# A change to a kernel

A Trainium2 kernel in raw Bass. Each change is traced through the code before it is run; then its result is given, and at the end why.

## The inputs

From the reference program:

~~~python
kernel_name = 'mk_decoder_preln_d1_seqx_r4_41ae4d'
~~~

The reference program's inputs, by name, type and shape:

~~~text
x: float32 [8, 512, 256]
ctx_1024: float32 [8, 64, 256]
mask_SxS2_ik1: int32 [512, 64]
L0_attn_w_q: float32 [16, 64, 256]
L0_attn_w_k: float32 [16, 64, 256]
L0_attn_w_v: float32 [16, 64, 256]
L0_attn_w_o: float32 [1024, 256]
L0_xattn_Wq: float32 [256, 256]
L0_xattn_bq: float32 [256]
L0_xattn_Wk: float32 [256, 256]
L0_xattn_bk: float32 [256]
L0_xattn_Wv: float32 [256, 256]
L0_xattn_bv: float32 [256]
L0_ffn_w1_w: float32 [1024, 256]
L0_ffn_w1_s: float32 [1024]
L0_ffn_w2_w: float32 [1024, 256]
L0_ffn_w2_s: float32 [1024]
L0_ffn_h1_w: float32 [1024, 1024]
L0_ffn_h1_s: float32 [1024]
L0_ffn_h2_w: float32 [1024, 1024]
L0_ffn_h2_s: float32 [1024]
L0_ffn_w3_w: float32 [256, 1024]
L0_ffn_w3_s: float32 [256]
~~~

## The kernel

This version passes the check below. Parts that the changes do not touch are left out, as marked.

~~~python
import concourse.bass as bass
from concourse import mybir
from contextlib import ExitStack
B, T, C, H = 8, 512, 256, 16
NT = 4
NEG = -1e30
EPS = 1e-5
NG, NP = B * H, B * H // 2
FIRST_BYTE = 16512
class Waits:
    def __init__(self, e):
        self.e, self.at = e, {}
    def wait_ge(self, sem, n):
        if n > self.at.get(sem.name, 0):
            self.at[sem.name] = n
            self.e.wait_ge(sem, n)
# ... lines 17 to 180 left out
        if kind in ("ls", "lc", "rs", "ln0", "ln2", "tt2", "rows", "rows_high", "rows_low"):
# ... lines 182 to 187 left out
BY_BLOCK = 2
def later():
    ln = ("lsum", "lpow", "lnorm")
    def xs(b):
# ... lines 192 to 200 left out
    def also(b, at):
        n = b + 1
        out = []
        if n < B:
            first = 1 if b == 0 else 0
# ... lines 206 to 227 left out
    for b in range(B):
        if b == B - 1:
            o.append(("flag", 1))
        if b:
            for m in range(8):
                o += [(k, b, m) for k in ("g", "u", "silu", "hm")]
                if b == B - 1 and m == 2:
                    o += [("ft", 1), ("fm", 1)]
                if m:
                    o += [("hh", b, m - 1), ("hl", b, m - 1)]
                if b == B - 1 and m in (3, 5):
# ... lines 239 to 245 stand in the diff
            elif (b, m) == (0, 1):
                o += [("h", 0, 1)] + also(0, ("h", 1)) + [("gelu", 0, 1), ("hst", 0, 1), ("big", 16)]
            elif (b, m) == (0, 3):
                o += [("h", 0, 3), ("ft", 0), ("fm", 0), ("gelu", 0, 3), ("hst", 0, 3)] + also(0, ("h", 3))
            else:
                o += [(k, b, m) for k in ("h", "gelu", "hst")] + also(b, ("h", m))
            if b == 0 and m == 2:
                o.append(("flag", 0))
            if 0 < b < 6 and m < 2:
                o.append(("look", 2 * b - 2 + m))
# ... lines 256 to 278 stand in the diff
         for engine in BATCH}
for _engine in ORDER:
    ORDER[_engine] += later()
def counted(engine, *kinds):
    seq = [i for i in ORDER[engine] if i[0] in kinds]
    return {i[1:] if len(kinds) == 1 else i: n + 1 for n, i in enumerate(seq)}
def program(nc, A, out):
    RMAX = bass.bass_isa.ReduceOp.max
    f32, f32r, i32 = mybir.dt.float32, mybir.dt.float32r, mybir.dt.int32
    ACT, ALU, AX = mybir.ActivationFunctionType, mybir.AluOpType, mybir.AxisListType
    root = ExitStack()
    x1_d = nc.dram_tensor("x1_scratch", (B, T, C), f32, kind="Internal").ap()
# ... lines 291 to 296 stand in the diff
    x2_v = x2_d.rearrange("b (t p) c -> b p t c", p=128)
    out_v = out.rearrange("b (t p) c -> b p t c", p=128)
    def sem(name):
        return root.enter_context(nc.semaphore(name))
    def at(kb, name, shape, dt=f32):
        return nc.alloc_sbuf_tensor_at(name, shape, dt, offset=FIRST_BYTE + round(1024 * kb))
    psum = [root.enter_context(nc.psum_tensor(f"bank{i}", [128, 512], f32)) for i in range(8)]
    ident = at(0, "ident", [128, 128])
    half = at(0.5, "half", [128, NT])
    small = at(0.53125, "lnsmall", [128, NT, 9])
    stats = [at(0.6875 + 0.09375 * i, f"stats{i}", [128, 24]) for i in range(4)]
# ... lines 308 to 314 stand in the diff
    Wq = at(L, "Wq", [128, 2, 2, 1024], f32r)
    Wk = at(L + 16, "Wk", [128, 2, 2, 1024], f32r)
    Wv = at(L + 32, "Wv", [128, 2, 2, 1024], f32r)
    Vb = [at(L + k, f"V{i}", [128, NT, 4, 256], f32r) for i, k in enumerate((48, 148))]
    XTb = [at(L + 64 + 8 * i, f"XT{i}", [128, 2, 2, 512], f32r) for i in range(2)]
    xn = at(L + 80, "xn", [128, NT, 256])
# ... lines 321 to 330 left out
    w1 = at(L, "w1", [128, 2, 2, 1024], f32r)
    w2 = at(L + 16, "w2", [128, 2, 2, 1024], f32r)
# ... lines 333 to 337 left out
    mi = mneg[:, :].bitcast(i32)
    bvb = at(L + 46, "bvb", [128, 256])
    bqf = at(L + 47, "bqf", [128, 256])
    kT = at(L + 48, "kT", [128, 2, 2, 512], f32r)
# ... lines 342 to 348 stand in the diff
    qf = [at(L + 88 + 2 * i, f"qf{i}", [128, 512]) for i in range(2)]
    xs = [at(L + k, f"xs{i}", [128, NT, 256]) for i, k in enumerate((84, 118))]
    xns = at(L + 80, "xns0", [128, NT, 256])
# ... lines 352 to 354 left out
    pf = [at(L + 108 + 2 * i, f"pf{i}", [128, 4, 128]) for i in range(2)]
# ... lines 356 to 359 left out
    s3b = at(L + 117, "s3b", [128, 256])
    go = at(L + 122, "go", [128, 1024])
    hw = [at(L + k, f"hw{m}", [128, 2, 1024], f32r) for m, k in enumerate((148, 156, 128, 136, 164, 172, 180, 188))]
    Hb = [at(L + k, f"Hb{m}", [128, 2, 512], f32r) for m, k in enumerate((32, 36, 40, 48, 52, 56, 60, 144))]
# ... lines 364 to 369 stand in the diff
    s_x1st = [sem("s_x1st0"), sem("s_x1st1")]
    s_ald = [sem(f"s_ald{k}") for k in range(7)]
    s_x0 = sem("s_x0")
# ... lines 373 to 389 left out
    def part(w, i, c, a, b):
# ... lines 391 to 394 left out
    for name, W, scale, c, a, b, k in (
# ... lines 396 to 399 left out
        src = A[name].rearrange("p (k f) -> p k f", k=2)
        src = src[:, :, a:b] if c is None else src[:, c, a:b]
        t = stage[k].rearrange("p (k f) -> p k f", k=2) if c is None else stage[k][:, 0:b - a]
        apieces.append((src, part(W, 0, c, a, b), part(W, 1, c, a, b), scale, t, k))
    for c in range(2):
        cs = slice(c * 1024, c * 1024 + 1024)
        apieces.append((A["wo"][:, cs], flat(Wo, 0)[:, cs], flat(Wo, 1)[:, cs], 1.0, stage[5 + c], 5 + c))
    again = {7: 3, 8: 5, 9: 6}
# ... lines 408 to 419 stand in the diff
            use, turn = (turn % 8,), turn + 1
        else:
            continue
        banks[item] = [psum[k] for k in use]
        earlier[item] = [user[k] for k in use if user[k] is not None]
        for j, k in enumerate(use):
            user[k] = (item, j)
    bank = {item: b[0] for item, b in banks.items()}
    def read_done(item, j):
# ... lines 429 to 436 left out
        if kind in ("k", "q"):
# ... lines 438 to 454 left out
        if kind in ("xs", "xsr"):
# ... lines 456 to 465 left out
            return s_h, 8 * n + a[1] + 1
        if kind == "ft":
# ... lines 468 to 476 stand in the diff
        return banks[item]
    def keep_warm(e, out, n):
        for _ in range(n):
# ... lines 480 to 503 left out
    def pe_attention(e, w):
# ... lines 505 to 515 left out
        def rows(b, j):
# ... lines 517 to 522 left out
        def project(P, kind):
            b, fs = P // 8, slice(P % 8 * 128, P % 8 * 128 + 128)
            W, X = (Wk if kind == "k" else Wq), XTb[b % 2]
# ... lines 526 to 593 left out
        def copy(dst, src, scale=1.0):
            return e.activation(dst, src, ACT.Copy, scale=scale)
# ... lines 596 to 630 left out
        def minus(dst, a, b):
            return e.tensor_tensor(dst, a, b.bitcast(f32), ALU.subtract)
# ... lines 633 to 707 left out
            e.tensor_tensor_reduce(P_tile(P, i, a), banks["S", P, max(i, 1)][a][:, slice(*S_COLS[i])], cmask[:, 512 - n:512], -1.0, 3.0e38,
                                   ALU.add, ALU.min, stats[P % 4][:, k:k + 1]).then_inc(s_max, 1)
# ... lines 710 to 761 left out
    def sp_attention(e, w):
        def piece(j):
            src, hi, lo, scale, tile, k = apieces[j]
# ... lines 765 to 796 left out
    s_xtt, s_xtv, s_xts, s_xtd = sem("s_xtt"), sem("s_xtv"), sem("s_xts"), sem("s_xtd")
    s_xk, s_xkf, s_xkhi, s_xklo = sem("s_xk"), sem("s_xkf"), sem("s_xkhi"), sem("s_xklo")
    s_xf, s_xfhi, s_xflo = sem("s_xf"), sem("s_xfhi"), sem("s_xflo")
    s_bq, s_bqhi, s_bqlo, s_xc, s_xcf = sem("s_bq"), sem("s_bqhi"), sem("s_bqlo"), sem("s_xc"), sem("s_xcf")
    s_xv, s_xvf, s_xvhi, s_xvlo = sem("s_xv"), sem("s_xvf"), sem("s_xvhi"), sem("s_xvlo")
    s_xsc, s_xsT, s_xd = sem("s_xsc"), sem("s_xsT"), sem("s_xd")
    s_xS, s_xmask, s_xe, s_xr = sem("s_xS"), sem("s_xmask"), sem("s_xe"), sem("s_xr")
    s_xpT, s_xphi, s_xplo = sem("s_xpT"), sem("s_xphi"), sem("s_xplo")
    s_xo, s_xacc2, s_x2st = sem("s_xo"), sem("s_xacc2"), sem("s_x2st")
    s_gu, s_silu, s_h = sem("s_gu"), sem("s_silu"), sem("s_h")
    s_hhi, s_hlo = [sem("s_hhi0"), sem("s_hhi1")], sem("s_hlo")
# ... lines 808 to 818 stand in the diff
    halves = [rowtile[:, a:a + 512] for a in (0, 512)]
    wholes = {"A": (stA[:, :], 4), "B": (stB[:, :], 5), "F": (go[:, :], 6), "C": (stC[:, :], 7)}
    ct = A["ctxT"].rearrange("p k n -> p (k n)")
    for src, dst, cs, k in ((ct, ctr, 0, 0), (ct, ctr, 1, 1), (A["xwk"], XWk, 0, 0), (A["xwq"], XWq, 0, 1),
                            (A["xwv"], XWv, 0, 0)):
        c = slice(cs * 512, cs * 512 + 512)
        pieces.append((src[:, c], fl4(dst, 0)[:, c], fl4(dst, 1)[:, c], halves[k], k))
    for W, n, tiles in ((w1, "w1", "BA"), (w2, "w2", "BA")):
        for k in range(2):
            cs = slice(k * 1024, k * 1024 + 1024)
# ... lines 829 to 837 left out
    T_P0 = max(n for (P, _), n in T_at.items() if P == NP - 2)
    def split_done(js):
        for j in js:
            yield s_lo2, j + 1
# ... lines 842 to 857 stand in the diff
        return s_xtd, 64 * (b - BY_BLOCK + 1)
    def xt_rows(b, which, j):
        if b < BY_BLOCK:
            return bank["xt", b, which, j][:, :]
# ... lines 862 to 873 left out
        on = m in POOL_HI
        return s_hhi[0 if on else 1], (3 if on else 5) * b + len([i for i in range(m + 1) if (i in POOL_HI) == on])
    def pe_rest(e, w, steps):
        low = e.alloc_register("low_parts")
# ... lines 878 to 890 left out
        def hidden(out, src, m, ready, new=None, scores_of=0):
            for c in range(8):
                cs = slice(c * 128, c * 128 + 128)
                if c == 4 and scores_of:
                    scores_by_rows(scores_of)
                w.wait_ge(*ready(c))
                e.matmul(out[:, :], hw[m][:, 0, cs], src(0, c), start=c == 0, stop=False)
                if c < 7:
                    e.matmul(out[:, :], hw[m][:, 0, cs], src(1, c), start=False, stop=False)
            if new is not None:
                look_up(new)
            with e.If_ne(low, 0):
                for c in range(8):
                    e.matmul(out[:, :], hw[m][:, 1, c * 128:c * 128 + 128], src(0, c), start=False, stop=False)
            return e.matmul(out[:, :], hw[m][:, 0, 896:1024], src(1, 7), start=False, stop=True)
        for item in ORDER["PE"]:
# ... lines 907 to 1000 left out
            elif kind in ("g", "u"):
# ... lines 1002 to 1004 left out
                W, js = (w1, W1) if kind == "g" else (w2, W2)
# ... lines 1006 to 1019 left out
                e.matmul(out[:, :], W[:, 0, 1, ms], XTs[:, 1, 1, :], start=False, stop=True).then_inc(s_gu, 1)
            elif kind == "h":
                b, m = a
                out, = claim(w, item)
                if b == 0:
                    for s in split_done((9 + m,)):
# ... lines 1026 to 1058 stand in the diff
        for item in ORDER["ACT"]:
            kind, *a = item
            if kind in steps:
                steps[kind](*a)
            elif kind == "fh":
                src, hi, lo, tile, k = pieces[a[0]]
# ... lines 1065 to 1067 left out
                copy(hi, tile).then_inc(s_hi2, 1)
            elif kind == "big":
                src, hi, lo, tile, k = pieces[a[0]]
                w.wait_ge(s_lo2, a[0] + 1)
                e.activation(tile, lo.bitcast(f32), ACT.Abs, accum_out=rmax[0][:, a[0] - 5:a[0] - 4]).then_inc(s_big, 1)
            elif kind == "xkh":
                w.wait_ge(s_xkf, a[0] + 1)
                w.wait_ge(s_av, 2 * (NP - 4))
                copy(kT[:, 0, a[0], :], qf[a[0]][:, :]).then_inc(s_xkhi, 1)
            elif kind == "xvh":
                w.wait_ge(s_xvf, a[0] + 1)
                w.wait_ge(s_S, 3 * NP)
                copy(vT[:, a[0], 0, :], qf[a[0] % 2][:, 0:256]).then_inc(s_xvhi, 1)
            elif kind == "xth":
# ... lines 1082 to 1084 left out
                elif which:
                    w.wait_ge(s_xtv, b - BY_BLOCK + 1)
# ... lines 1087 to 1141 left out
            elif kind == "silu":
# ... lines 1143 to 1155 left out
                e.activation(gt[n % 3][:, :], bank["g", b, m][:, :], ACT.Silu,
                             scale=s1c[:, 0, m:m + 1]).then_inc(s_silu, 1)
            elif kind == "hh" and a[1] not in POOL_HI:
# ... lines 1159 to 1161 left out
                if b:
                    w.wait_ge(s_hid, 8 * b)
# ... lines 1164 to 1169 left out
                copy(Hb[m][:, 0, :], gt[n % 3][:, :]).then_inc(s_hhi[1], 1)
            elif kind == "gelu":
                b, m = a
                n = 8 * b + m
                w.wait_ge(s_hid, n + 1)
                w.wait_ge(s_hst[n % 2], 16 * (n // 2))
                if n < 2:
                    for s in staged_done((13,)):
                        w.wait_ge(*s)
                e.activation(go_[n % 2], bank["h", b, m][:, :], ACT.Gelu, scale=s1c[:, 2, m:m + 1]).then_inc(s_gelu, 1)
            elif kind == "w3":
                w.wait_ge(s_wl3[a[0]], 16)
# ... lines 1182 to 1207 stand in the diff
        for item in ORDER["DVE"]:
            kind, *a = item
            if kind in steps:
                steps[kind](*a)
            elif kind == "fl":
                src, hi, lo, tile, k = pieces[a[0]]
                w.wait_ge(s_hi2, a[0] + 1)
                minus(lo, tile, hi).then_inc(s_lo2, 1)
            elif kind == "mask":
# ... lines 1217 to 1219 left out
                e.tensor_scalar(mneg[:, :], m01[:, :], 1.0, 1e9, ALU.subtract, ALU.mult).then_inc(s_m01, 1)
            elif kind == "bqa":
                w.wait_ge(s_v, NP)
                w.wait_ge(s_cld[2], 16)
                for m in range(2):
                    e.tensor_scalar(bqf[:, m * 128:m * 128 + 128], ident[:, :], 0.0, bqk[:, 0, m:m + 1], ALU.mult,
                                    ALU.add).then_inc(s_bq, 1)
# ... lines 1227 to 1348 left out
            elif kind == "xpl":
                b = a[0]
                w.wait_ge(s_xphi, b + 1)
                if b == 0:
                    minus(pT[:, 1, :], bank["xpt", 0][:, :], pT[:, 0, :]).then_inc(s_xplo, 1)
                else:
                    me = own[b % 2]
                    minus(pT[own[1 - b % 2], 1, :], bank["xpt", b][me, :], pT[me, 0, :]).then_inc(s_xplo, 1)
            elif kind == "xoa":
                b, tt = a
                w.wait_ge(s_xs[0], 16 * (b + 1))
                w.wait_ge(s_xo, 2 * b + tt + 1)
# ... lines 1361 to 1366 left out
            elif kind == "hm":
# ... lines 1368 to 1370 left out
                w.wait_ge(s_gu, 2 * n + 2)
                w.wait_ge(s_silu, n + 1)
                w.wait_ge(s_cld[3], 16)
                e.scalar_tensor_tensor(g[:, :], bank["u", b, m][:, :], s1c[:, 1, m:m + 1], g[:, :], ALU.mult,
                                       ALU.mult).then_inc(s_h, 1)
            elif kind == "hl":
                b, m = a
                g = gt[(8 * b + m) % 3]
                w.wait_ge(*hhi_at(b, m))
                minus(Hb[m][:, 1, :], g[:, :], Hb[m][:, 0, :]).then_inc(s_hlo, 1)
            elif kind == "flag":
# ... lines 1382 to 1388 stand in the diff
                e.tensor_reduce(flags[:, 2 * i:2 * i + 1], r, AX.X, ALU.max).then_inc(s_found, 1)
            elif kind == "fm":
                w.wait_ge(s_ft, FLAGS.index(a[0]) + 1)
                e.tensor_reduce(flags[0:1, 2 * a[0] + 1:2 * a[0] + 2], bank["ft", a[0]][0:1, 0:128], AX.X, ALU.max).then_inc(s_flag, 1)
            elif kind == "look":
                k = a[0]
                bits = stA[:, :].bitcast(i32)
                w.wait_ge(s_look, 16 * (k + 1))
                e.tensor_scalar(bits, bits, 0xFFF, None, ALU.bitwise_and).then_inc(s_and, 1)
                w.wait_ge(s_and, k + 1)
                e.tensor_reduce(rmax[1][:, k:k + 1], bits, AX.X, ALU.max, apply_absolute_value=True).then_inc(s_rest, 1)
            elif kind == "w3":
# ... lines 1401 to 1432 stand in the diff
            if kind in steps:
                steps[kind](*a)
            elif kind == "pz":
                w.wait_ge(s_T, T_P0)
                for i in range(2):
                    e.memset(pf[i][:, :, :], 0.0).then_inc(s_pz, 1)
# ... lines 1439 to 1442 left out
            elif kind == "hh" and a[1] in POOL_HI:
# ... lines 1444 to 1446 left out
                if b:
                    w.wait_ge(s_hid, 8 * b)
                else:
                    w.wait_ge(s_xv, 4)
                    w.wait_ge(s_xf, 2)
                    w.wait_ge(s_xc, 1)
# ... lines 1453 to 1466 stand in the diff
            if kind == "xload":
                b = a[0]
# ... lines 1469 to 1476 left out
                e.dma_start(xs[i][:, :, :], x1_v[b]).then_inc(s_xs[i], 16)
# ... lines 1478 to 1481 left out
            elif kind == "ld":
                src, hi, lo, tile, k = pieces[a[0]]
# ... lines 1484 to 1487 left out
                e.dma_start(tile, src).then_inc(s_ld2[k], 16)
            elif kind == "mb":
                w.wait_ge(s_v, NP)
                e.dma_start(mi, A["mask"]).then_inc(s_cld[0], 16)
                e.dma_start(bvb[:, :], A["bv"].broadcast_to([128, 256])).then_inc(s_cld[1], 16)
# ... lines 1493 to 1500 left out
            elif kind == "td":
# ... lines 1502 to 1507 left out
                w.wait_ge(s_xtt, 4 * (b - BY_BLOCK + 1))
                e.dma_start(xt_d[b].rearrange("q p f -> p q f"), xtt[:, :, :]).then_inc(s_xts, 16)
                w.wait_ge(s_xts, 16 * (b - BY_BLOCK + 1))
# ... lines 1511 to 1513 left out
            elif kind == "xst":
                w.wait_ge(s_xacc2, 2 * a[0] + 2)
                e.dma_start(x2_v[a[0]], xs[0][:, :, :]).then_inc(s_x2st, 16)
            elif kind == "hst":
# ... lines 1518 to 1520 left out
                e.dma_start(h_d[b, m], go_[n % 2]).then_inc(s_hst[n % 2], 16)
            elif kind == "lookld":
# ... lines 1523 to 1527 left out
                e.dma_start(stA[:, :], looks[k]).then_inc(s_look, 16)
            elif kind == "w3":
                k = a[0]
                if k == 0:
                    w.wait_ge(s_rest, len(looks))
                else:
# ... lines 1534 to 1571 stand in the diff
            w.wait_ge(s_hst[i], 16 * 4 * B)
    with nc.Block() as block:
        @block.sync
        def _(e):
# ... lines 1576 to 1579 left out
        def _(e):
# ... lines 1581 to 1583 left out
        def _(e):
# ... lines 1585 to 1587 left out
        def _(e):
# ... lines 1589 to 1591 left out
        def _(e):
# ... lines 1593 to 1600 left out
    I = {k: np.asarray(v) for k, v in inputs.items()}
# ... lines 1602 to 1637 left out
~~~

## The check

Each version is built for the chip and then run in the instruction-level simulator with its race detector on. The run must end, and the outputs must be finite and agree with the reference within bounds. A version can fail by a data race, a semaphore race, a deadlock, NaN or inf, wrong values, a read of memory that it has not written, or a refusal by the build. The simulator fills memory that was never written with NaN and refuses most reads of bytes that still belong to an earlier tile.

## Change 1, to the kernel above

~~~diff
--- before.py
+++ after.py
@@ -239,7 +239,7 @@
                     o.append(("w3", m // 2 - 1))
             o += [("hh", b, 7), ("hl", b, 7)] + also(b, ("w", 7))
         if b == B - 1:
-            o += [("gfetch", 0, m) for m in range(4)] + [("wfetch", 0), ("wfetch", 1)]
+            o += [("src", 0, r) for r in ("11", "12", "22")] + [("wld", 0), ("wld", 1), ("src", 0, "21"), ("xg", 0), ("xg", 1)]
         for m in range(8):
             if (b, m) == (0, 0):
                 o += [("h", 0, 0)] + also(0, ("h", 0)) + [("gelu", 0, 0), ("hst", 0, 0), ("big", 15)]
@@ -256,23 +256,63 @@
             if (0 < b < 6 and m == 0) or (b < 5 and m == 2):
                 o.append(("lookld", look))
                 look += 1
+            if 1 <= b <= 4:
+                j = 2 * b - 2 + m // 4
+                o.append((("sumld", "sums", "sumst", "sumlook")[m % 4], j))
             if b == B - 1:
-                if m:
-                    o.append(("wsplit", m - 1))
-                    if m < 7:
-                        o.append(("wfetch", m + 1))
-                if 0 < m < 5:
-                    o += [("gsplit", 0, 2 * m - 2), ("gsplit", 0, 2 * m - 1)]
-                if m < 4:
-                    o.append(("gfetch", 0, m + 4))
-    o += [("wsplit", 7), ("use", 1)]
-    for b in range(B):
-        o.append(("xg", b))
-        o += [("gh", b, m) for m in range(8)]
-        if b + 1 < B:
-            for m in range(8):
-                o += [("gfetch", b + 1, m), ("gsplit", b + 1, m)]
-        o.append(("gout", b))
+                if m < 5:
+                    o.append(("wld", m + 2))
+                if 1 < m < 6:
+                    o += [(k, 0, 0, m - 2) for k in ("oh", "ol")]
+                if m == 6:
+                    o += [("tsum", 0, j, k) for j in range(3) for k in range(4)]
+    o.append(("use", 1))
+    for p in range(B // 2):
+        o += pair(p)
+    return o
+PRODUCTS = 7
+QUARTER = {1: 0, 4: 1, 5: 2, 6: 3}
+def pair(p):
+    o = []
+    last = p == B // 2 - 1
+    def after(i, m):
+        if i == 0:
+            return [("s1", p, m)]
+        if i == 1:
+            return [("c11", p, m)]
+        return [(("u2", "u3", "c21", "c22", "c12")[i - 2], p, m)]
+    def split(q, m):
+        return [("ge", p, q, m)] * (q > 0) + [("Gh", p, q, m), ("Gl", p, q, m)]
+    for i in range(PRODUCTS):
+        new = (p, i + 1) if i < PRODUCTS - 1 else (p + 1, 0)
+        for m in range(4):
+            o.append(("prod", p, i, m))
+            if new[0] < B // 2:
+                o += [("oh", *new, m), ("ol", *new, m)]
+            if m:
+                o += after(i, m - 1)
+            if m > 1 and i in QUARTER:
+                o += split(QUARTER[i], m - 2)
+        o += after(i, 3)
+        if i in QUARTER:
+            o += split(QUARTER[i], 2) + split(QUARTER[i], 3)
+        if i == 0:
+            if p:
+                o += [("go", p - 1, 3), ("of", 2 * p - 1), ("xg", 2 * p + 1)]
+            o += [("tsum", p, 3, k) for k in range(4)]
+        if i == 2:
+            o.append(("go", p, 0))
+        if 2 <= i <= 5 and not last:
+            o.append(("src", p + 1, ("11", "12", "22", "21")[i - 2]))
+        if i == 5:
+            if not last:
+                o += [("tsum", p + 1, j, k) for j in range(3) for k in range(4)]
+            o += [("go", p, 1), ("of", 2 * p)]
+            if not last:
+                o.append(("xg", 2 * p + 2))
+    o.append(("go", p, 2))
+    if last:
+        o += [("go", p, 3), ("of", 2 * p + 1)]
     return o
 LOOP = range(6)
 ORDER = {engine: steps(HEAD[engine]) + [i for c in LOOP for i in batch(engine, c)] + steps(TAIL[engine])
@@ -291,6 +331,7 @@
     x2_d = nc.dram_tensor("x2_scratch", (B, T, C), f32, kind="Internal").ap()
     xt_d = nc.dram_tensor("xt_scratch", (B, 4, 128, 256), f32, kind="Internal").ap()
     xa_d = nc.dram_tensor("xa_scratch", (B, 4, 128, 256), f32, kind="Internal").ap()
+    ws_d = nc.dram_tensor("ws_scratch", (7, 128, 2048), f32, kind="Internal").ap()
     h_d = nc.dram_tensor("h_scratch", (B, 8, 128, T), f32, kind="Internal").ap()
     x_in = A["x"].rearrange("b (t p) c -> b p t c", p=128)
     x1_v = x1_d.rearrange("b (t p) c -> b p t c", p=128)
@@ -308,7 +349,7 @@
     sm = at(1.0625, "sm0", [128, NT, 9])
     st = at(1.21875, "st0", [128, 12])
     flags = at(1.28125, "flags", [128, 8])
-    rmax = [at(1.375 + 0.0625 * i, f"rmax{i}", [128, 16]) for i in range(2)]
+    rmax = [at(1.3125, "rmax0", [128, 16]), at(1.375, "rmax1", [128, 32])]
     bqk = at(1.5, "bqk", [128, 2, 2])
     s1c = at(1.53125, "s1c", [128, 4, 8])
     L = 1.65625
@@ -342,7 +383,6 @@
     kq = at(L + 92, "kq", [128, 2, B, 2, 64], f32r)
     ctr = at(L + 56, "ctr", [128, 2, 2, 512], f32r)
     XTs = at(L + 64, "XTs0", [128, 2, 2, 512], f32r)
-    hx = [at(L + 64 + 2 * i, f"hx{i}", [128, 512]) for i in range(4)]
     stA = at(L + 76, "stageA", [128, 1024])
     bqr = at(L + 82, "bqr", [128, 2, 2, 128], f32r)
     stB = at(L + 72, "stageB", [128, 1024])
@@ -364,6 +404,15 @@
     gt = [at(L + k, f"gt{i}", [128, 512]) for i, k in enumerate((46, 126, 196))]
     kbias = at(L + 200, "kbias", [128, 512])
     stC = at(L + 202, "stageC", [128, 1024])
+    opb = [at(L + k, f"op{i}", [128, 4, 2, 512], f32r) for i, k in enumerate((0, 172))]
+    srcb = [at(L + k, f"src{i}", [128, 4, 512]) for i, k in enumerate((64, 16, 24, 72, 80))]
+    wset = [at(L + k, f"ws{i}", [128, 4, 4, 128], f32r) for i, k in enumerate((108, 198, 148, 156, 128, 136, 164))]
+    sA = at(L + 188, "sA", [128, 4, 512])
+    uB = at(L + 48, "uB", [128, 4, 512])
+    G = [at(L + k, f"G{i}", [128, 2, 512], f32r) for i, k in enumerate((32, 36, 40, 44, 56, 60, 144, 122))]
+    Gf = [at(L + k + 2, f"Gf{i}", [128, 512]) for i, k in enumerate((32, 36, 40, 44, 56, 60, 144, 122))]
+    xg = [at(L + k, f"xg{i}", [128, NT, 256]) for i, k in enumerate((118, 88))]
+    fout = [at(L + k, f"ft{i}", [128, 512]) for i, k in enumerate((126, 196))]
     s_const = sem("s_const")
     s_cld = [sem(f"s_cld{k}") for k in range(5)]
     s_xld = [sem(f"s_xld{k}") for k in range(3)]
@@ -408,12 +457,12 @@
     K_W, Q_W, V_W, O_W = (1, 5), (2, 7), (3, 8), 10
     STAGED = {(0, 0): 2, (0, 1): 3, (1, 0): 8, (1, 1): 5}
     banks, earlier = {}, {}
-    user, turn, turn_h = [None] * 8, 0, 0
+    user, turn = [None] * 8, 0
     for item in ORDER["PE"]:
-        if item[0] == "gh":
-            use, turn_h = (turn_h % 4,), turn_h + 1
-        elif item[0] == "gout":
-            use = (4, 5, 6, 7)
+        if item[0] == "prod":
+            use = (item[3],)
+        elif item[0] == "go" and item[2] in (0, 2):
+            use = (4, 5) if item[2] == 0 else (6, 7)
         elif item[0] in ("S", "T"):
             use, turn = (turn % 8, (turn + 1) % 8), turn + 2
         elif item[0] in ("rows", "k", "q", "v", "AV", "O", "xk", "xf", "xc", "xv", "xs", "xsr", "xpt", "xt", "xo", "ft", "g", "u", "h"):
@@ -468,9 +517,11 @@
             return s_flag, FLAGS.index(n) + 1
         if kind == "h":
             return s_gelu, 8 * n + a[1] + 1
-        if kind == "gh":
-            return s_gelu2, 8 * n + a[1] + 1
-        return s_fs, 2 * (4 * n + j) + 1
+        if kind == "prod":
+            if a[1] < 2:
+                return (s_s1, 4 * n + a[2] + 1) if a[1] == 0 else (s_ge, ge_at["c11", n, a[2]])
+            return s_add, add_at[("u2", "u3", "c21", "c22", "c12")[a[1] - 2], n, a[2]]
+        return s_fs, 4 * (2 * n + a[1] // 2) + 2 * j + 1
     def claim(w, item):
         for before, j in earlier[item]:
             w.wait_ge(*read_done(before, j))
@@ -808,11 +859,17 @@
     s_hid, s_gelu, s_hst = sem("s_hid"), sem("s_gelu"), [sem("s_hst0"), sem("s_hst1")]
     s_rest, s_found, s_ft, s_flag = sem("s_rest"), sem("s_found"), sem("s_ft"), sem("s_flag")
     s_look, s_and = sem("s_look"), sem("s_and")
-    s_hl, s_h2hi, s_h2lo = [sem(f"s_hl{k}") for k in range(8)], sem("s_h2hi"), sem("s_h2lo")
+    s_sld, s_sst, s_ssum, s_slook = sem("s_sld"), sem("s_sst"), sem("s_ssum"), sem("s_slook")
+    s_sand = sem("s_sand")
+    s_src, s_T2 = [sem(f"s_src{k}") for k in range(5)], sem("s_T2")
+    s_ws = [sem(f"s_ws{k}") for k in range(3)]
+    s_ohi, s_olo, s_pr = sem("s_ohi"), sem("s_olo"), sem("s_pr")
+    s_s1, s_add, s_ge = sem("s_s1"), sem("s_add"), sem("s_ge")
+    s_Ghi, s_Glo, s_go = sem("s_Ghi"), sem("s_Glo"), sem("s_go")
     s_wl3, s_w3hi, s_w3lo = [sem("s_wl3_0"), sem("s_wl3_1")], sem("s_w3hi"), sem("s_w3lo")
-    s_hid2, s_gelu2, s_ghi, s_glo = sem("s_hid2"), sem("s_gelu2"), sem("s_ghi"), sem("s_glo")
-    s_out, s_fs, s_xg = sem("s_out"), sem("s_fs"), sem("s_xg")
-    s_final = [sem(f"s_final{t}") for t in range(NT)]
+    s_out, s_fs = sem("s_out"), sem("s_fs")
+    s_xg = [sem(f"s_xg{k}") for k in range(2)]
+    s_final = [sem(f"s_final{t}") for t in range(4)]
     fl4 = lambda w, i: w[:, i].rearrange("p k f -> p (k f)")
     pieces = []
     rowtile = xns[:, :, :].rearrange("p t c -> p (t c)")
@@ -842,16 +899,37 @@
     def staged_done(js):
         for j in js:
             yield (s_big, j - 4) if j >= 5 else (s_lo2, j + 1)
-    Gb = [x[:, :, :, :].rearrange("p a k f -> p (a k f)").rearrange("p (c n) -> p c n", c=8) for x in (w1, w2)]
     w3f = [kq[:, :, :, :, :].rearrange("p a b k n -> p (a b k n)"), vT[:, :, :, :].rearrange("p a b n -> p (a b n)")]
     w3 = [x.rearrange("p (c n) -> p c n", c=8) for x in w3f]
-    hl = [t[:, :] for t in qf] + [t[:, :, :].rearrange("p t k -> p (t k)") for t in pf] + [t[:, :] for t in hx]
-    xnf = xns[:, :, :].rearrange("p t c -> p (t c)")
     xsf = xs[0][:, :, :].rearrange("p t c -> p (t c)")
-    ot = [xnf[:, 256 * t:256 * t + 256] for t in range(NT)]
     go_ = [go[:, 0:512], go[:, 512:1024]]
     stage3 = [stA[:, :], xsf]
     looks = [A["h2"][m] for m in range(8)] + [A["w3"][:, 0:1024], A["w3"][:, 1024:2048]]
+    SET = (0, 1, 2, 4, 6, 5, 3)
+    add_at, ge_at = counted("DVE", "u2", "u3", "c21", "c22", "c12"), counted("ACT", "c11", "ge")
+    def roles(p):
+        r = {"11": 0, "12": 1, "22": 2, "21": 3, "T3": 4}
+        for _ in range(p):
+            r = {"11": r["11"], "12": r["T3"], "22": r["21"], "21": r["12"], "T3": r["22"]}
+        return r
+    def loads(p, role):
+        at = roles(p)[role]
+        n = sum(roles(q)[x] == at for q in range(p + 1) for x in ("11", "12", "22", "21"))
+        return s_src[at], 16 * n
+    def operand(p, i):
+        r = roles(p)
+        return srcb[r[("11", "21", "11", "T3", "21", "12", "22")[i]]]
+    def made(p, i, k):
+        if i in (0, 1, 6):
+            return loads(p, ("11", "21")[i] if i < 2 else "22")
+        return s_T2, 16 * p + 4 * {2: 2, 3: 0, 4: 3, 5: 1}[i] + k + 1
+    def product_at(p, i, m):
+        return 28 * p + 4 * i + m + 1
+    def slot(p, q, m):
+        return 4 * (q % 2) + m
+    def slot_free(p, q):
+        n = (4 * p + q - 2) // 2 + 1
+        return (s_go, n) if q % 2 == 0 else (s_out, 2 * n)
     def ln_at(b, which):
         return 4 * LN.index((b, which))
     def moved(b):
@@ -1026,33 +1104,53 @@
                         w.wait_ge(*s)
                 hidden(out, lambda i, c: Hb[c][:, i, :], m, lambda c: (s_hlo, 8 * b + c + 1),
                        {(0, 0): 3, (0, 4): 0}.get((b, m)), b + 1 if m == (2 if b == 0 else 1) and b + 1 < B else 0).then_inc(s_hid, 1)
-            elif kind == "gh":
-                b, m = a
+            elif kind == "prod":
+                p, i, m = a
                 out, = claim(w, item)
-                w.wait_ge(s_w3lo, 2 + m + 1)
-                hidden(out, lambda i, c: Gb[i][:, c, :], m, lambda c: (s_h2lo, 8 * b + c + 1)).then_inc(s_hid2, 1)
-            elif kind == "gout":
-                b = a[0]
+                x, W = opb[(7 * p + i) % 2], wset[i]
+                fresh = i not in (1, 3, 6)
+                w.wait_ge(s_ws[i % 3], 16 * (i // 3 + 1))
+                w.wait_ge(s_olo, 4 * (7 * p + i) + 4)
+                with e.If_ne(low, 0):
+                    for k in range(4):
+                        for part in range(2):
+                            n = e.matmul(out[:, :], W[:, m, k, :].bitcast(f32), x[:, k, part, :].bitcast(f32),
+                                         start=fresh and k == part == 0, stop=k == 3 and part == 1, skip_group_check=True)
+                    n.then_inc(s_pr, 1)
+                with e.Else():
+                    for k in range(4):
+                        for part in range(2):
+                            n = e.matmul(out[:, :], W[:, m, k, :], x[:, k, part, :], start=fresh and k == part == 0,
+                                         stop=k == 3 and part == 1, skip_group_check=True)
+                    n.then_inc(s_pr, 1)
+            elif kind == "go":
+                p, q = a
+                if q in (0, 2):
+                    claim(w, item)
+                out = psum[4:6] if q < 2 else psum[6:8]
                 w.wait_ge(s_w3lo, 2)
-                out = claim(w, item)
                 rows = [slice(t * 128, t * 128 + 128) for t in range(NT)]
-                for tiles in ((0, 1), (2, 3)) if b < B - 1 else ((0, 1), (2,), (3,)):
-                    for c in range(8):
-                        w.wait_ge(s_ghi, 8 * b + c + 1)
-                        for t in tiles:
-                            e.matmul(out[t][:, 0:256], Hb[c][:, 0, rows[t]], w3[0][:, c, :], start=c == 0, stop=False)
-                        if c == 7:
-                            with e.If_ne(low, 0):
-                                for k in range(8):
-                                    for t in tiles:
-                                        e.matmul(out[t][:, 0:256], Hb[k][:, 0, rows[t]], w3[1][:, k, :], start=False,
-                                                 stop=False)
-                        w.wait_ge(s_glo, 8 * b + c + 1)
-                        for t in tiles:
-                            i = e.matmul(out[t][:, 0:256], Hb[c][:, 1, rows[t]], w3[0][:, c, :], start=False,
-                                         stop=c == 7)
-                            if c == 7:
-                                i.then_inc(s_out, 1)
+                k0, first = 4 * (q in (1, 2)), q in (0, 2)
+                for j in range(2):
+                    at = [out[j][:, 256 * t:256 * t + 256] for t in range(2)]
+                    for c in range(4):
+                        g = G[slot(p, q, c)]
+                        for part in range(2):
+                            w.wait_ge((s_Ghi, s_Glo)[part], 4 * (4 * p + q) + c + 1)
+                            for t in range(2):
+                                n = e.matmul(at[t], g[:, part, rows[2 * j + t]], w3[0][:, k0 + c, :],
+                                             start=first and c == part == t == 0, stop=c == 3 and part == 1,
+                                             skip_group_check=True)
+                            if c == 3 and part == 0:
+                                with e.If_ne(low, 0):
+                                    for k in range(4):
+                                        for t in range(2):
+                                            e.matmul(at[t], G[slot(p, q, k)][:, 0, rows[2 * j + t]], w3[1][:, k0 + k, :],
+                                                     start=False, stop=False, skip_group_check=True)
+                    if not first:
+                        n.then_inc(s_out, 1)
+                    elif j == 1:
+                        n.then_inc(s_go, 1)
     def act_rest(e, w, steps):
         def copy(dst, src):
             return e.activation(dst, src, ACT.Copy)
@@ -1182,26 +1280,40 @@
                 w.wait_ge(s_xS, B)
                 w.wait_ge(s_xo, 2 * B)
                 copy(w3f[0][:, a[0] * 1024:a[0] * 1024 + 1024], stage3[a[0]]).then_inc(s_w3hi, 1)
-            elif kind == "wsplit":
-                m = a[0]
-                w.wait_ge(s_wl3[m % 2], 16 * (m // 2 + 2))
-                w.wait_ge(s_hid, 8 * (B - 1) + m + 1)
-                copy(hw[m][:, 0, :], stage3[m % 2]).then_inc(s_w3hi, 1)
-            elif kind == "gh":
-                b, m = a
-                n = 8 * b + m
-                w.wait_ge(s_hid2, n + 1)
-                w.wait_ge(s_glo, n - 1)
-                if n < 2:
-                    w.wait_ge(s_hlo, 8 * B)
-                e.activation(gt[n % 2][:, :], bank[item][:, :], ACT.Gelu,
-                             scale=s1c[:, 3, m:m + 1]).then_inc(s_gelu2, 1)
-                w.wait_ge(s_gelu2, n + 1)
-                if b:
-                    w.wait_ge(s_out, 4 * b)
-                else:
+            elif kind == "oh":
+                p, i, k = a
+                g = 7 * p + i
+                w.wait_ge(*made(p, i, k))
+                if g == 0:
+                    w.wait_ge(s_gu, 16 * B)
+                elif g == 1:
                     w.wait_ge(s_hid, 8 * B)
-                copy(Hb[m][:, 0, :], gt[n % 2][:, :]).then_inc(s_ghi, 1)
+                else:
+                    w.wait_ge(s_pr, 4 * (g - 1))
+                copy(opb[g % 2][:, k, 0, :], operand(p, i)[:, k, :]).then_inc(s_ohi, 1)
+            elif kind == "s1":
+                p, m = a
+                w.wait_ge(s_pr, product_at(p, 0, m))
+                if p:
+                    w.wait_ge(s_add, add_at["c22", p - 1, m])
+                copy(sA[:, m, :], psum[m][:, :]).then_inc(s_s1, 1)
+            elif kind == "c11":
+                p, m = a
+                w.wait_ge(s_pr, product_at(p, 1, m))
+                w.wait_ge(*slot_free(p, 0))
+                e.activation(Gf[slot(p, 0, m)][:, :], psum[m][:, :], ACT.Gelu,
+                             scale=s1c[:, 3, m:m + 1]).then_inc(s_ge, 1)
+            elif kind == "ge":
+                p, q, m = a
+                x = Gf[slot(p, q, m)][:, :]
+                w.wait_ge(s_add, add_at[(None, "c21", "c22", "c12")[q], p, m])
+                f = m + 4 * (q < 3)
+                e.activation(x, x, ACT.Gelu, scale=s1c[:, 3, f:f + 1]).then_inc(s_ge, 1)
+            elif kind == "Gh":
+                p, q, m = a
+                w.wait_ge(s_ge, ge_at[("ge", p, q, m) if q else ("c11", p, m)])
+                w.wait_ge(*slot_free(p, q))
+                copy(G[slot(p, q, m)][:, 0, :], Gf[slot(p, q, m)][:, :]).then_inc(s_Ghi, 1)
     def dve_rest(e, w, steps):
         def minus(dst, x, y):
             return e.tensor_tensor(dst, x, y.bitcast(f32), ALU.subtract)
@@ -1382,7 +1494,8 @@
                 i = a[0]
                 if i == 1:
                     w.wait_ge(s_rest, len(looks))
-                    r = rmax[1][:, 0:len(looks)]
+                    w.wait_ge(s_slook, 8)
+                    r = rmax[1][:, 0:len(looks) + 8]
                 else:
                     w.wait_ge(s_big, LOOKED[i])
                     r = rmax[0][:, 0:LOOKED[i]]
@@ -1401,32 +1514,61 @@
                 cs = slice(a[0] * 1024, a[0] * 1024 + 1024)
                 w.wait_ge(s_w3hi, a[0] + 1)
                 minus(w3f[1][:, cs], stage3[a[0]], w3f[0][:, cs]).then_inc(s_w3lo, 1)
-            elif kind == "wsplit":
-                m = a[0]
-                w.wait_ge(s_w3hi, m + 3)
-                minus(hw[m][:, 1, :], stage3[m % 2], hw[m][:, 0, :]).then_inc(s_w3lo, 1)
-            elif kind == "gsplit":
-                b, m = a
-                w.wait_ge(s_h2hi, 8 * b + m + 1)
-                minus(Gb[1][:, m, :], hl[m], Gb[0][:, m, :]).then_inc(s_h2lo, 1)
-            elif kind == "gh":
-                b, m = a
-                n = 8 * b + m
-                w.wait_ge(s_ghi, n + 1)
-                minus(Hb[m][:, 1, :], gt[n % 2][:, :], Hb[m][:, 0, :]).then_inc(s_glo, 1)
-            elif kind == "gout":
+            elif kind == "sumlook":
+                j = a[0]
+                bits = stC[:, :].bitcast(i32)
+                w.wait_ge(s_sst, 48 * j + 48)
+                e.tensor_scalar(bits, bits, 0xFFF, None, ALU.bitwise_and).then_inc(s_sand, 1)
+                w.wait_ge(s_sand, j + 1)
+                e.tensor_reduce(rmax[1][:, len(looks) + j:len(looks) + j + 1], bits, AX.X, ALU.max,
+                                apply_absolute_value=True).then_inc(s_slook, 1)
+            elif kind == "ol":
+                p, i, k = a
+                g = 7 * p + i
+                w.wait_ge(s_ohi, 4 * g + k + 1)
+                minus(opb[g % 2][:, k, 1, :], operand(p, i)[:, k, :], opb[g % 2][:, k, 0, :]).then_inc(s_olo, 1)
+            elif kind == "u2":
+                p, m = a
+                w.wait_ge(s_pr, product_at(p, 2, m))
+                w.wait_ge(s_s1, 4 * p + m + 1)
+                if p:
+                    w.wait_ge(s_add, add_at["c12", p - 1, m])
+                e.tensor_tensor(uB[:, m, :], psum[m][:, :], sA[:, m, :], ALU.add).then_inc(s_add, 1)
+            elif kind == "u3":
+                p, m = a
+                w.wait_ge(s_pr, product_at(p, 3, m))
+                w.wait_ge(s_add, add_at["u2", p, m])
+                e.tensor_tensor(sA[:, m, :], psum[m][:, :], sA[:, m, :], ALU.add).then_inc(s_add, 1)
+            elif kind in ("c21", "c22", "c12"):
+                p, m = a
+                i, q, x = {"c21": (4, 1, sA), "c22": (5, 2, sA), "c12": (6, 3, uB)}[kind]
+                w.wait_ge(s_pr, product_at(p, i, m))
+                w.wait_ge(s_add, add_at["u3", p, m])
+                w.wait_ge(*slot_free(p, q))
+                if slot(p, q, m) == 7:
+                    w.wait_ge(s_hst[0], 64 * B)
+                    w.wait_ge(s_hst[1], 64 * B)
+                e.tensor_tensor(Gf[slot(p, q, m)][:, :], psum[m][:, :], x[:, m, :],
+                                ALU.add).then_inc(s_add, 1)
+            elif kind == "Gl":
+                p, q, m = a
+                w.wait_ge(s_Ghi, 16 * p + 4 * q + m + 1)
+                minus(G[slot(p, q, m)][:, 1, :], Gf[slot(p, q, m)][:, :], G[slot(p, q, m)][:, 0, :]).then_inc(s_Glo, 1)
+            elif kind == "of":
                 b = a[0]
-                for t in range(NT):
-                    n, o = 4 * b + t, ot[t]
+                s3 = s3b[:, :].rearrange("p (o n) -> p o n", o=1).broadcast_to([128, 2, 256])
+                for j in range(2):
+                    n = 2 * b + j
+                    o = fout[j][:, :].rearrange("p (t n) -> p t n", t=2)
+                    x = xg[b % 2][:, 2 * j:2 * j + 2, :]
                     w.wait_ge(s_out, n + 1)
                     w.wait_ge(s_cld[4], 16)
-                    w.wait_ge(s_final[t], 16 * b)
-                    if b == 0:
-                        w.wait_ge(s_xtv, B - BY_BLOCK)
-                    e.tensor_tensor(o, banks[item][t][:, 0:256], s3b[:, :], ALU.mult).then_inc(s_fs, 1)
+                    w.wait_ge(s_fs, 2 * n - 2)
+                    e.tensor_tensor(o, psum[4 + 2 * (b % 2) + j][:, :].rearrange("p (t n) -> p t n", t=2), s3,
+                                    ALU.mult).then_inc(s_fs, 1)
                     w.wait_ge(s_fs, 2 * n + 1)
-                    w.wait_ge(s_xg, 16 * (b + 1))
-                    e.tensor_tensor(o, o, xs[1][:, t, :], ALU.add).then_inc(s_fs, 1)
+                    w.wait_ge(s_xg[b % 2], 16 * (b // 2 + 1))
+                    e.tensor_tensor(x, x, o, ALU.add).then_inc(s_fs, 1)
     def pool_rest(e, w, steps):
         for item in ORDER["POOL"]:
             kind, *a = item
@@ -1453,14 +1595,36 @@
                     if m == 7:
                         w.wait_ge(s_av, 2 * NP)
                 e.tensor_scalar(Hb[m][:, 0, :], gt[n % 3][:, :], 1.0, 1.0, ALU.mult, ALU.mult).then_inc(s_hhi[0], 1)
-            elif kind == "gsplit":
-                b, m = a
-                w.wait_ge(s_hl[m], 16 * (b + 1))
-                if b:
-                    w.wait_ge(s_hid2, 8 * b)
-                else:
-                    w.wait_ge(s_gu, 16 * B)
-                e.tensor_scalar(Gb[0][:, m, :], hl[m], 1.0, 1.0, ALU.mult, ALU.mult).then_inc(s_h2hi, 1)
+            elif kind == "sums":
+                j = a[0]
+                x = [stC[:, 256 * q:256 * q + 256] for q in range(4)]
+                w.wait_ge(s_sst, 48 * j + 32)
+                e.tensor_tensor(x[3], x[2], x[3], ALU.add).then_inc(s_ssum, 1)
+                e.tensor_tensor(x[2], x[0], x[2], ALU.subtract).then_inc(s_ssum, 1)
+                w.wait_ge(s_ssum, 4 * j + 2)
+                e.tensor_tensor(x[0], x[3], x[0], ALU.subtract).then_inc(s_ssum, 1)
+                w.wait_ge(s_ssum, 4 * j + 3)
+                e.tensor_tensor(x[1], x[1], x[0], ALU.subtract).then_inc(s_ssum, 1)
+            elif kind == "tsum":
+                p, j, k = a
+                r = roles(p)
+                out, x, y = ((("T3", "22", "12"), ("12", "12", "11"), ("11", "22", "12"), ("21", "21", "11")))[j]
+                out, x, y = (srcb[r[n]][:, k, :] for n in (out, x, y))
+                if j == 0:
+                    w.wait_ge(*loads(p, "22"))
+                    w.wait_ge(*loads(p, "12"))
+                    if p:
+                        w.wait_ge(s_olo, 28 * p)
+                    else:
+                        w.wait_ge(s_w3lo, 2)
+                        w.wait_ge(s_xtv, B - BY_BLOCK)
+                else:
+                    if j == 1:
+                        w.wait_ge(*loads(p, "11"))
+                    else:
+                        w.wait_ge(s_olo, 28 * p + 4 * (j - 2) + k + 1)
+                    w.wait_ge(s_T2, 16 * p + 4 * (j - 1) + k + 1)
+                e.tensor_tensor(out, x, y, ALU.subtract).then_inc(s_T2, 1)
     def sp_rest(e, w):
         for item in ORDER["SP"]:
             kind, *a = item
@@ -1534,38 +1698,77 @@
                     w.wait_ge(s_ln2, ln_at(B - 1, 1) + 4)
                     w.wait_ge(s_x2st, 16 * B)
                 e.dma_start(stage3[k], A["w3"][:, k * 1024:k * 1024 + 1024]).then_inc(s_wl3[k], 16)
-            elif kind == "wfetch":
-                m = a[0]
-                w.wait_ge(s_w3lo, m + 1)
-                e.dma_start(stage3[m % 2], A["h2"][m]).then_inc(s_wl3[m % 2], 16)
-            elif kind == "gfetch":
-                b, m = a
-                n = 8 * b + m
-                if n < 4:
-                    w.wait_ge(s_xvlo, 4)
-                    w.wait_ge(s_xpT, B)
-                    w.wait_ge(*moved(B - 1))
-                elif b == 0:
+            elif kind == "sumld":
+                j = a[0]
+                m, cs = j // 2, slice(256 * (j % 2), 256 * (j % 2) + 256)
+                if j == 0:
+                    for s in staged_done((15,)):
+                        w.wait_ge(*s)
+                w.wait_ge(s_slook, j)
+                for i in range(2):
+                    e.dma_start(stC[:, 512 * i:512 * i + 512].rearrange("p (h f) -> p h f", h=2),
+                                A["h2"][m + 4 * i].rearrange("p (h f) -> p h f", h=2)[:, :, cs]).then_inc(s_sld, 16)
+            elif kind == "sums":
+                j = a[0]
+                m = j // 2
+                cs = slice(512 * m + 256 * (j % 2), 512 * m + 256 * (j % 2) + 256)
+                w.wait_ge(s_sld, 32 * (j + 1))
+                e.dma_start(ws_d[0:2, :, cs].rearrange("s p f -> p s f"),
+                            stC[:, 0:512].rearrange("p (s f) -> p s f", s=2)).then_inc(s_sst, 16)
+                e.dma_start(ws_d[6, :, cs], stC[:, 768:1024]).then_inc(s_sst, 16)
+            elif kind == "sumst":
+                j = a[0]
+                m = j // 2
+                cs = slice(512 * m + 256 * (j % 2), 512 * m + 256 * (j % 2) + 256)
+                w.wait_ge(s_ssum, 4 * j + 4)
+                e.dma_start(ws_d[2:6, :, cs].rearrange("s p f -> p s f"),
+                            stC[:, :].rearrange("p (s f) -> p s f", s=4)).then_inc(s_sst, 16)
+            elif kind == "wld":
+                i = a[0]
+                w.wait_ge(s_sst, 48 * 8)
+                if i < 2:
+                    w.wait_ge(s_xo, 2 * B)
+                    w.wait_ge(s_slook, 8)
+                else:
+                    w.wait_ge(s_hid, 8 * (B - 1) + i - 1)
+                    if i > 2:
+                        w.wait_ge(s_ws[i % 3], 16 * (i // 3))
+                e.dma_start(wset[i][:, :, :, :].bitcast(f32).rearrange("p m k n -> p (m k n)"), ws_d[SET[i]]).then_inc(s_ws[i % 3], 16)
+            elif kind == "src":
+                p, r = a
+                if p == 0:
                     w.wait_ge(s_gu, 16 * B)
-                else:
-                    w.wait_ge(s_h2lo, n - 7)
-                w.wait_ge(s_hst[n % 2], 16 * (n // 2 + 1))
-                e.dma_start(hl[m], h_d[b, m]).then_inc(s_hl[m], 16)
+                    if r == "21":
+                        w.wait_ge(s_w3lo, 2)
+                        w.wait_ge(s_xo, 2 * B)
+                else:
+                    i = {"11": 2, "12": 3, "22": 4, "21": 5}[r]
+                    w.wait_ge(s_olo, 28 * (p - 1) + 4 * i + 4)
+                    w.wait_ge(s_T2, 16 * p)
+                b, m0 = 2 * p + (r[1] == "2"), 4 * (r[0] == "2")
+                w.wait_ge(s_hst[0], 64 * (b + 1))
+                w.wait_ge(s_hst[1], 64 * (b + 1))
+                sem_, _ = loads(p, r)
+                e.dma_start(srcb[roles(p)[r]][:, :, :], h_d[b, m0:m0 + 4].rearrange("k p t -> p k t")).then_inc(sem_, 16)
             elif kind == "xg":
                 b = a[0]
-                if b:
-                    w.wait_ge(s_fs, 8 * b)
-                else:
+                if b == 0:
                     w.wait_ge(s_ln2, ln_at(B - 1, 0) + 4)
+                elif b == 1:
+                    w.wait_ge(s_xts, 16 * (B - BY_BLOCK))
+                    w.wait_ge(s_xklo, 2)
+                else:
+                    for j in range(2):
+                        w.wait_ge(s_final[2 * (b % 2) + j], 16 * (b // 2))
                 w.wait_ge(s_x2st, 16 * (b + 1))
-                e.dma_start(xs[1][:, :, :], x2_v[b]).then_inc(s_xg, 16)
-            elif kind == "gout":
+                e.dma_start(xg[b % 2][:, :, :], x2_v[b]).then_inc(s_xg[b % 2], 16)
+            elif kind == "of":
                 b = a[0]
-                for t in range(NT):
-                    w.wait_ge(s_fs, 2 * (4 * b + t) + 2)
-                    e.dma_start(out_v[b][:, t, :], ot[t]).then_inc(s_final[t], 16)
-        for t in range(NT):
-            w.wait_ge(s_final[t], 16 * B)
+                for j in range(2):
+                    w.wait_ge(s_fs, 2 * (2 * b + j) + 2)
+                    e.dma_start(out_v[b][:, 2 * j:2 * j + 2, :], xg[b % 2][:, 2 * j:2 * j + 2, :]).then_inc(s_final[2 * (b % 2) + j], 16)
+        for t in range(4):
+            w.wait_ge(s_final[t], 16 * (B // 2))
         w.wait_ge(s_x2st, 16 * B)
         for i in range(2):
             w.wait_ge(s_x1st[i], 16 * (B // 2))
~~~

### Trace

1. The diff, in order.
 - `later()` and `pair(p)`: the second layer becomes seven Winograd products per pair of batches.
 - DRAM `ws_d` is added. `rmax1` widens to 32 columns and `rmax0` moves to 1.3125. `hx` goes.
 - `opb`, `srcb`, `wset`, `sA`, `uB`, `G`, `Gf`, `xg`, `fout` overlay old tiles.
 - Bank table: `prod` on banks 0-3, `go` on 4-5 or 6-7, with new `read_done` values.
 - New semaphores and helpers `roles`, `loads`, `made`, `slot`, `slot_free`.
 - PE gets `prod` and `go`; ACT gets `oh`, `s1`, `c11`, `ge`, `Gh`; DVE gets `sumlook`, `ol`, `u2`, `u3`, `c21`, `c22`, `c12`, `Gl`, `of`; POOL gets `sums`, `tsum`; SP gets the loads and stores.

2. Small tiles. `flags` is 32 bytes, 1.28125 to 1.3125 KiB. `rmax0` is 64 bytes, ending at 1.375. `rmax1` is 128 bytes, ending at 1.5, where `bqk` begins. Columns used in `rmax1`: 10 looks plus 8 sums = 18 of 32.

3. Weight sums. `stC` quarters x0, x1 hold W11, W12 and x2, x3 hold W21, W22. SP stores x0, x1 to sets 0, 1 and x3 to set 6. POOL waits `s_sst, 48 * j + 32`; trip j=0 needs 32, both stores. The third store waits `s_ssum, 4 * j + 4`, so it cannot supply that 32. Then x3=W21+W22, x2=W11-W21, x0=x3-x0 after `s_ssum` 2, x1=x1-x0 after 3. Sets 2..5 are S2, S4, S3, S1. `sumlook` overwrites the tile only after 48, and the next `sumld` waits `s_slook, j`. At j=7, `wld` asks for 384 = 48*8. Closed.

4. Is the algebra right? `SET=(0,1,2,4,6,5,3)` pairs W11·B11, W12·B21, S2·T2, S3·T3, W22·operand, S1·T1, S4·B22. `tsum`: T3=B22-B12, T1=B12-B11, T2=B22-T1, and "21" becomes B21-T2, which is minus T4. Products 1, 3, 6 have `fresh` false, so the banks hold P1+P2, P6+P7, P5+P3. `u2`=P6+P1, `u3` adds P6+P7 to P1, `c21` adds the negated P4, `c22` adds P5, and `c12` adds P5+P3 to U2. All four quadrants are correct.

5. Accumulating onto a bank that another engine reads: does product 1 wait for `s1`? `claim` uses the last user, product 0, giving `s_s1, 4*n+m+1`. Product 2 waits for `c11`; products 3 to 6 wait for u2, u3, c21, c22; the next pair's product 0 waits for c12. Each read is therefore finished before the bank is written, which meets the bank-collision rule of the Trainium skill's PSUM page.

6. `go` puts two 256-column outputs in one bank, and only `first and c == part == t == 0` starts. The Trainium skill's PSUM page says that first matmul clears the bits of the whole bank on the written quadrants, so t=1's first matmul without the flag overwrites. q=1 then adds to q=0. q=0,1 form batch 2p with `k0` 0, 4; q=2,3 form batch 2p+1 with `k0` 4, 0, matching c22 and c12. The `ge` scale uses +4 for q<3 and m for q=3: correct. For `of`, b=2p needs `s_out` 4p+1+j, which `go(p,1)` supplies. The next claim reads `s_fs` 4b+2j+1, the multiply that reads the bank.

7. G slots. `slot_free(0,0)` and `(0,1)` give 0. `(0,2)` gives `s_go` 1, which is `go(0,0)`; `(0,3)` gives `s_out` 2, which is `go(0,1)`; `(1,0)` gives `s_go` 2; `(1,1)` gives `s_out` 4. `(3,3)` gives `s_out` 14 = 12+2. `Gf` is the low half of `G`: `Gl` reads and writes the same elements after `s_Ghi`, when ACT's read is over. Slot 7 lies on `go`, and its first writer `c21` waits both `s_hst` at 512. Closed.

8. Source rotation. p=0 slots: 11:0, 12:1, 22:2, 21:3, T3:4. p=1: 11:0, 12:4, 22:3, 21:1, T3:2. A reload of slot 0 waits `s_olo` 12 (product 2 split) and `s_T2` 16 (the last read of T2). Roles 12, 22, 21 wait on products 3, 4, 5, which are the slots they inherit. T3 of p=1 writes slot 2, read last by product 6, and waits `s_olo, 28 * p`. In `tsum`, j=2 overwrites "11" only after `ol(p,0,k)`; j=3 after `ol(p,1,k)`. Each slot is loaded at most once per pair, so each `loads` count is one DMA at a time. Closed also at p=3, where no `src` follows.

9. Operand buffers. `opb[g%2]` is reused after `s_pr, 4*(g-1)`, all of product g-2. g=0 lies on `w1` (0 to 16) and waits `s_gu, 16*B`; g=1 lies on hw5 and hw6 (172 to 188) and waits `s_hid` 64.

10. `wset` over old memory. Set 2 at 148 is hw0 and waits `s_hid` 57; set 6 at 164 is hw4 and waits 61. Sets 0, 1 wait `s_xo` 16 and `s_slook` 8; 112 to 116 and 198 to 200 have left-out owners. `s_ws[i%3]`: set 3 waits 16 before adding, set 6 waits 32, and product 6 asks for 48. Closed as far as printed.

11. Remaining overlays. `sA` on hw7 and `uB` on Hb3, Hb4 are first written after an `s_pr` that PE issues after every `h`; the Trainium skill's tensor engine page has matmuls complete in program order. `srcb[4]` on `xns` and `xs[0]` waits `s_w3lo` 2 and `s_xtv` 6. `xg[1]` on `qf` drops `s_xvlo`, but SP has already passed `s_gu, 16*B`, and the work before it is behind that wait. What sits at 44 to 46 is left out.

12. Could a queue deadlock? ACT's `oh(p,2)` needs j=2, which needs `ol(p,0)`, issued earlier. `oh(p,4)` needs j=3, listed after i=0, which needs `ol(p,1)` from the i=0 loop. `oh(p+1,0)` needs a load listed after i=2. `c22` needs `go(p,0)`, listed at i=2; pair p+1's `c21` needs `go(p,3)`, listed at its i=0. `xg(2p+2)` follows `of(2p)`, and `xg(2p+1)` follows `of(2p-1)`. No cycle.

13. Tail of `of`: `fout[j]` reuse waits `s_fs, 2*n-2`, the add of n-2. `xg` reload waits `s_final` 16*(b//2). The four final semaphores each get four stores, 64 = 16*(B//2).

14. Legality. `wset` is f32r but filled by DMA through a `bitcast(f32)`, which avoids a cast on SP. Are unrounded words multiplied as f32r? `sumlook` and `look` test the low 12 bits, and flag 1 waits `s_slook, 8`. A nonzero low part takes the fp32 branch. Whether the builder objects to an f32r operand without a rounding producer, the Trainium skill does not say. POOL touches no PSUM operand, and every DVE add has one PSUM input at most. `e.Else()` has no printed earlier use.

15. Weighing. No printed line yields a race, wrong algebra or a cycle. Residual risk is the f32r weights by DMA, `e.Else()`, the staging piece behind `staged_done((15,))`, and overlays with left-out owners. The riskiest new access is the T3 overwrite of a source slot, closed by `w.wait_ge(s_olo, 28 * p)`. The forecast is a pass.

Verdict before the run: it passes the check (chance of passing: 75 in 100).

### Result

The version passed the check.

## Why change 1 passed

A near version failed with a data race:

~~~text
RaceCondition: Single-core race (core 0)
WRITE(Gf7_174) without proper synchronization with prior op READ(go_121) that updates s_hst1 to 512, but this WRITE only waited on s_hst1 >= 496. The prior op is SDMA packets on HWDGE queue of SP (qSPDynamicHW) engines 0,1,2,3,4,5,6,7,8,9,10,11,12,13,14,15 (#260 on engine 0).
Prior Instruction I-648 :  SP DMACopy wait:S[s_gelu]>=64 out=[dt.float32@h_scratch_set+4128768:[[512, 128], [1, 512]]] in=[dt.float32@go_121_set+512:[[1024, 128], [1, 512]]] queue=qSPDynamicHW mode=Copy oob_is_err=True cce_op=AluOpType.bypass single_packet=False ant_dge_precooked=True  update:S[s_hst1]+=16
[cut]
~~~

From that version to this one:

~~~diff
--- before.py
+++ after.py
@@ -1546,4 +1546,7 @@
                 w.wait_ge(s_add, add_at["u3", p, m])
                 w.wait_ge(*slot_free(p, q))
+                if slot(p, q, m) == 7:
+                    w.wait_ge(s_hst[0], 64 * B)
+                    w.wait_ge(s_hst[1], 64 * B)
                 e.tensor_tensor(Gf[slot(p, q, m)][:, :], psum[m][:, :], x[:, m, :],
                                 ALU.add).then_inc(s_add, 1)
~~~

The tightest reuse is slot 7. `G` entry 7 starts at `L + 122`, where `go` lies. `Gf[7]`, 2 KiB further on, covers the same bytes as `go_[1]`, the source of the odd `hst` stores. Its first writer is `c21` with p=0, m=3: `slot(0, 1, 3)` is 7, and `slot_free(0, 1)` asks only for `s_out` 0.

Two waits in the `c21`/`c22`/`c12` branch keep it right: `w.wait_ge(s_hst[0], 64 * B)` and the same on `s_hst[1]`. There are 64 stores, 32 per parity, so each semaphore ends at 512 = 64 * 8.

The near version lacks just these lines. Its message names `WRITE(Gf7_174)` against the read of `go_121`, ordered only to `s_hst1 >= 496`. That agrees with the last odd `gelu`, which waits 16 * 31 = 496 before n=63 and so cannot cover store n=63 itself. The p=0 `src` loads ask only for 64 and 128.

The rule, from the code and the message: a compute engine may overwrite a store's source only once the store's reads are known to be over, as its own completion increment shows. The DMA page of the Trainium skill agrees that only the full count means a DMA is done. The even half is covered too: `Gh` writes `G[7][:, 0, :]` after `ge`, which waits for `c21`.

On a chip. No chip run of this version is shown, and a pass in the simulator leaves that open.

The trace in hindsight. The forecast was right. Step 7 decided the case: it saw that slot 7 lies on `go` and that `c21` waits both `s_hst` semaphores at 512. The near version's race is the fault that this wait removes. Step 15 ranked the T3 overwrite as riskiest, closed by `w.wait_ge(s_olo, 28 * p)`; no run of a version without that wait is shown.

The pass settles, for the checker, step 14's doubts about f32r weights filled by DMA and about `e.Else()`, and the doubts over owners in left-out lines: 112 to 116 and 198 to 200 in step 10, 44 to 46 in step 11, and the staging piece in step 15. The doubts over owners and the staging piece rested on unseen code.

To carry over. When a new tile overlays a DMA store's source, check that its first writer, when it is a compute engine, is ordered after the last store's reads, for instance by a wait for the full count on each semaphore used; the wait for reusing that buffer (here 496) falls one store short of 512.
